# A change to a kernel

A Trainium2 kernel in raw Bass. Each change is traced through the code before it is run; then its result is given, and at the end why.

## The inputs

The reference program's inputs, by name, type and shape:

~~~text
x: float32 [8, 512, 256]
ctx_512: float32 [8, 1601, 128]
L0_attn_Wq: float32 [256, 16, 64]
L0_attn_Wkv_down: float32 [256, 64]
L0_attn_Wk_up: float32 [64, 16, 64]
L0_attn_Wv_up: float32 [64, 16, 64]
L0_attn_Wout: float32 [16, 64, 256]
L0_xattn_Wk: float32 [256, 256]
L0_xattn_bk: float32 [256]
L0_xattn_Wq: float32 [256, 256]
L0_xattn_bq: float32 [256]
L0_xattn_Wv: float32 [256, 256]
L0_xattn_bv: float32 [256]
L0_xattn_Wck: float32 [128, 256]
L0_xattn_bck: float32 [256]
L0_xattn_Wcq: float32 [256, 256]
L0_xattn_bcq: float32 [256]
L0_xattn_Wcv: float32 [128, 256]
L0_xattn_bcv: float32 [256]
L0_xattn_Wp: float32 [256, 256]
L0_xattn_bp: float32 [256]
L0_ffn_router_w: float32 [8, 256]
L0_ffn_router_b: float32 [8]
L0_ffn_experts_inter: float32 [7, 256, 1024]
L0_ffn_experts_out: float32 [7, 1024, 256]
~~~

## The kernel

This version passes the check below. Parts that the changes do not touch are left out, as marked.

~~~python
from contextlib import ExitStack
import concourse.bass as bass
from concourse import mybir
F32 = mybir.dt.float32
F32R = mybir.dt.float32r
BF16 = mybir.dt.bfloat16
I32 = mybir.dt.int32
U32 = mybir.dt.uint32
ALU = mybir.AluOpType
ACT = mybir.ActivationFunctionType
AX = mybir.AxisListType
P = 128
B, S, D = 8, 512, 256
DC = D // P
TT = S // P
H0, HD, LD = 16, 64, 64
PAIRS = H0 // 2
H1, HW = 16, 16
QUADS = H1 // 4
SC, CW = 1601, 128
SCP = SC + 1
CT = -(-SC // P)
LAST = SC - (CT - 1) * P
CH = TT + CT
NE, NX, FI = 8, 7, 1024
FC = FI // P
CAP = (B * S) // NE
SLOTS = NX * CAP
ROW = D + 4
FAR = 65536
WEIGHT_SLOTS = 2
MASKED = -1e30
EPS = 1e-5
RSQRT_SEED = 0x5F3759DF
# ... lines 35 to 38 left out
    def sb(self, name, shape, dt):
        return self.ctx.enter_context(self.nc.sbuf_tensor(name, shape, dt))
    def ps(self, name, shape, dt=F32):
        return self.ctx.enter_context(self.nc.psum_tensor(name, shape, dt))
    def sem(self, name):
        return self.ctx.enter_context(self.nc.semaphore(name))
class Chain:
    def __init__(self, engine, sem, first, passed=None):
        self.engine, self.sem, self.first, self.n, self.passed = engine, sem, first, 0, passed
    def link(self, ins, apart=False):
        self.n += 1
        ins.then_inc(self.sem, 1)
        self.engine.wait_ge(self.sem, self.first + self.n)
        if apart:
            self.engine.sem_inc(self.passed, 1)
def at_least(engine, sem, value):
    if not isinstance(value, int) or value > 0:
        engine.wait_ge(sem, value)
def wait_apart(engine, passed, sem, value):
    engine.wait_ge(sem, value)
    engine.sem_inc(passed, 1)
# ... lines 60 to 63 left out
def slotted_steps(engine, count, slots, body):
    for n in range(slots):
        body(n, n, slots)
    with engine.Fori(1, count // slots - 1) as m:
        for k in range(slots):
            body(m * slots + k, k, slots)
    for k in range(slots):
        body(count - slots + k, k, slots - 1 - k)
LN_LINKS = 14
def norm_stats(nc, chain, x, w):
    link = chain.link
    for t in range(TT):
        last = nc.vector.bn_stats(w["stats"][:, t, :], x[:, t, :])
    link(last, apart=True)
    for t in range(TT):
        last = nc.vector.bn_aggr(w["mv"][:, t, :], w["stats"][:, t, :])
    link(last)
def norm_root(nc, chain, w):
    link = chain.link
    var, y, a = w["var"][:, :], w["rstd"][:, :], w["newton"][:, :]
    link(nc.vector.tensor_scalar_add(var, w["mv"][:, :, 1], EPS))
    link(nc.vector.tensor_scalar(a.bitcast(I32), var.bitcast(I32), 1, None, ALU.logical_shift_right))
    link(nc.vector.tensor_scalar(y.bitcast(I32), a.bitcast(I32), -1.0, float(RSQRT_SEED), ALU.mult, ALU.add))
    for _ in range(3):
        link(nc.vector.scalar_tensor_tensor(out=a, in0=y, scalar=-0.5, in1=y, op0=ALU.mult, op1=ALU.mult))
        link(nc.vector.tensor_tensor(a, a, var, ALU.mult))
        link(nc.vector.scalar_tensor_tensor(out=y, in0=a, scalar=1.5, in1=y, op0=ALU.add, op1=ALU.mult))
def norm_apply(nc, x, xn, w):
    for t in range(TT):
        last = nc.vector.tensor_scalar(xn[:, t, :], x[:, t, :], w["mv"][:, t, 0:1], w["rstd"][:, t:t + 1],
                                       ALU.subtract, ALU.mult)
    return last
def layer_norm(nc, chain, x, xn, w, xn_free=None):
    n0 = chain.n
    norm_stats(nc, chain, x, w)
    norm_root(nc, chain, w)
    assert chain.n - n0 == LN_LINKS
    if xn_free:
        at_least(chain.engine, *xn_free)
    return norm_apply(nc, x, xn, w)
def ln_work(r, tag):
    return {"stats": r.sb(f"stats_{tag}", [P, TT, 6], F32), "mv": r.sb(f"mv_{tag}", [P, TT, 2], F32),
            "var": r.sb(f"var_{tag}", [P, TT], F32), "rstd": r.sb(f"rstd_{tag}", [P, TT], F32),
            "newton": r.sb(f"newton_{tag}", [P, TT], F32)}
# ... lines 108 to 111 left out
def transpose_tokens(nc, xn, ident, pT):
    for d in range(DC):
        for t in range(TT):
            last = nc.tensor.transpose(pT[:, d, t * P:(t + 1) * P], xn[:, t, d * P:(d + 1) * P], ident[:, :])
    return last
# ... lines 117 to 126 left out
        rw = r.sb("p_rw", [NE, D], F32)
# ... lines 128 to 212 left out
            nc.vector.tensor_copy(g["rwT"][:, :, :], pB[:, 2, 0:DC * NE].rearrange("p (c e) -> p c e", c=DC)).then_inc(rw_done, 1)
# ... lines 214 to 242 left out
                    last = nc.tensor.transpose(pB[:, n, q * LD:(q + 1) * LD], w[:, q * P:(q + 1) * P], g["ident"][0:LD, 0:LD])
# ... lines 244 to 246 left out
                last = nc.tensor.transpose(pB[:, 2, c * NE:(c + 1) * NE], rw[:, c * P:(c + 1) * P], g["ident"][0:NE, 0:NE])
# ... lines 248 to 268 left out
        K = 2
# ... lines 270 to 277 left out
        pT = r.ps("a_pT", [P, DC, S])
        pL = r.ps("a_pL", [P, S])
        pV = r.ps("a_pV", [P, TT, LD])
        pQ = r.ps("a_pQ", [P, 4, S])
        x_in, chain_s, xn_ready, tr_done, x_high, x_low = (r.sem(n) for n in (
            "a_x_in", "a_chain", "a_xn_ready", "a_tr_done", "a_x_high", "a_x_low"))
        lat_done, v_done, q_done, high, low, v_ready = (r.sem(n) for n in ("a_lat_done", "a_v_done", "a_q_done", "a_high", "a_low", "a_v_ready"))
        lat_out, passed = r.sem("a_lat_out"), r.sem("a_passed")
# ... lines 286 to 297 left out
            def batch(b, k, follow):
                wait_apart(sp, passed, low, b * JOBS + 1)
                wait_apart(sp, passed, v_ready, b + 1)
                sp.dma_start(g["lat_h"][b], lh[:, :].bitcast(F32)).then_inc(lat_out, 16)
                sp.dma_start(g["lat_l"][b], ll[:, :].bitcast(F32)).then_inc(lat_out, 16)
                sp.dma_start(g["lat_v"][b], v[:, :, :]).then_inc(lat_out, 16)
                for half in range(2):
                    wait_apart(sp, passed, low, b * JOBS + 1 + (half + 1) * HALF)
                    mine = slice(half * HALF, (half + 1) * HALF)
                    for src, dst in ((qh, g["q0h"]), (ql, g["q0l"])):
                        sp.dma_start(dst[bass.ds(b * PAIRS + half * HALF, HALF)].rearrange("q p n -> p q n"),
                                     src[:, mine, :].bitcast(F32)).then_inc(q_out[half], 16)
                    if half == 0 and follow >= 2:
                        wait_apart(sp, passed, xn_ready, b + 2)
                        load_x(b + 2)
# ... lines 313 to 336 left out
            def batch(b, k, follow):
                chain = Chain(dve, chain_s, (b + 1) * LN_LINKS, passed)
                at_least(dve, lat_out, b * 48)
                dve.wait_ge(high, b * JOBS + 1)
                nc.vector.tensor_tensor(ll[:, :], pL[0:LD, :], lh[0:LD, :].bitcast(F32), ALU.subtract).then_inc(low, 1)
                for q in range(PAIRS):
                    if q in NORM_AT and follow:
                        norm_part(b + 1, chain, NORM_AT.index(q))
                    if q == TURN_AT and follow:
                        split_x(b + 1, 1 - k)
                    if q % HALF == 0:
                        at_least(dve, q_out[q // HALF], b * 32)
                    dve.wait_ge(high, b * JOBS + q + 2)
                    nc.vector.tensor_tensor(ql[:, q, :], pQ[:, q % 4, :], qh[:, q, :].bitcast(F32), ALU.subtract).then_inc(low, 1)
# ... lines 351 to 358 left out
            def batch(b, k, follow):
                at_least(act, lat_out, b * 48)
                act.wait_ge(lat_done, b + 1)
                nc.scalar.activation(lh[:, :], pL[:, :], ACT.Copy).then_inc(high, 1)
                act.wait_ge(v_done, b + 1)
                nc.scalar.activation(v[:, :, :], pV[:, :, :], ACT.Copy).then_inc(v_ready, 1)
                for q in range(PAIRS):
                    if q == TURN_AT and follow:
                        turned(b + 1, 1 - k)
                    if q % HALF == 0:
                        at_least(act, q_out[q // HALF], b * 32)
                    act.wait_ge(q_done, b * PAIRS + q + 1)
                    nc.scalar.activation(qh[:, q, :], pQ[:, q % 4, :], ACT.Copy).then_inc(high, 1)
# ... lines 372 to 379 left out
            def batch(b, k, follow):
                pe.wait_ge(x_low, b * DC + DC)
                at_least(pe, low, b * JOBS - JOBS + 1)
                for d in range(DC):
                    last = three_passes(nc, pL[:, :], (g["ddh"][:, d, :, :], g["ddl"][:, d, :, :]), (xh[k][:, d, :], xl[k][:, d, :]),
                                        d == 0, d == DC - 1)
                last.then_inc(lat_done, 1)
                at_least(pe, v_ready, b)
                for t in range(TT):
                    for d in range(DC):
                        toks = slice(t * P, (t + 1) * P)
                        last = three_passes(nc, pV[:, t, :], (xh[k][:, d, toks], xl[k][:, d, toks]),
                                            (g["ddh"][:, d, 0, :], g["ddl"][:, d, 0, :]), d == 0, d == DC - 1)
                last.then_inc(v_done, 1)
                for q in range(PAIRS):
                    if q == TURN_AT and follow:
                        turn(b + 1)
                    at_least(pe, low, b * JOBS + q - 2 if q >= 4 else b * JOBS + q - 3)
                    for d in range(DC):
                        cols = slice(q * P, (q + 1) * P)
                        last = three_passes(nc, pQ[:, q % 4, :], (g["wth"][:, d, cols], g["wtl"][:, d, cols]),
                                            (xh[k][:, d, :], xl[k][:, d, :]), d == 0, d == DC - 1)
                    last.then_inc(q_done, 1)
            slotted_steps(pe, B, K, batch)
def latent_attention(nc, g):
    with ExitStack() as ctx:
        r = Resources(nc, ctx)
        K = 4
# ... lines 408 to 421 left out
        FAR = 3.0e38
# ... lines 423 to 427 left out
        KZ = 2
        q_in = [r.sem(f"b_q_in_{k}") for k in range(K)]
        row_in = [r.sem(f"b_row_in_{k}") for k in range(2)]
        stored = [r.sem(f"b_stored_{k}") for k in range(KZ)]
# ... lines 432 to 438 left out
        PIECES = 4
        ADDS = TT - 1
        MAXIMA = [("both", t) for t in range(2)] + [("one", t, h) for t in range(2, TT) for h in range(2)]
        TURN = ("turn",)
# ... lines 443 to 569 left out
            def store(it, k):
                act.wait_ge(z_ready, it + 1)
                act.dma_start(g["z0"][it], z[k % KZ][:, :]).then_inc(stored[k % KZ], 16)
# ... lines 573 to 608 left out
                    nc.tensor.transpose(pM[0:2 * TT, slot, 0:P], negm[k][:, :], g["ident"][:, :]).then_inc(job_done, 1)
# ... lines 610 to 667 left out
def cross_stage(nc, g, i):
    with ExitStack() as ctx:
# ... lines 670 to 673 left out
        xnT = r.sb("c_xnT", [P, DC, S], F32)
# ... lines 675 to 682 left out
        pO = r.ps("c_pO", [P, TT, D])
        pT = r.ps("c_pT", [P, DC, S])
        pJ = r.ps("c_pJ", [P, 4, 512])
        z_in, x_in, c_in, chain_s, ones_set = (r.sem(n) for n in ("c_z_in", "c_x_in", "c_c_in", "c_chain", "c_ones_set"))
        o_done, xn_ready, tr_done, xnT_ready = (r.sem(n) for n in ("c_o_done", "c_xn_ready", "c_tr_done", "c_xnT_ready"))
        job_done, high, low, vals, ctr = (r.sem(n) for n in ("c_job_done", "c_high", "c_low", "c_vals", "c_ctr"))
        keys_out, cvals_out, vals_out, passed = (r.sem(n) for n in ("c_keys_out", "c_cvals_out", "c_vals_out", "c_passed"))
# ... lines 690 to 761 left out
        def _(pool):
            nc.gpsimd.memset(vx[:, :, :, HW:2 * HW], 1.0).then_inc(ones_set, 1)
        @block.scalar
        def _(act):
            def batch(b):
                for n, job in enumerate(jobs):
# ... lines 768 to 777 left out
                    if job[0] in ("key", "split"):
# ... lines 779 to 783 left out
                        if job[0] == "key":
                            lo, wd = NCOL[job[2]]
                            dst, src, bias = ch[:, job[1], lo:lo + wd], pJ[:, n % 4, 0:wd], g["bias_col"][:, 3, job[1]:job[1] + 1]
                        else:
                            dst, src, bias = sh[:, job[1], job[2], :], pJ[:, n % 4, :], g["bias_col"][:, job[1], job[2]:job[2] + 1]
# ... lines 789 to 791 left out
        def _(dve):
            dve.wait_ge(ones_set, 1)
            def batch(b):
                chain = Chain(dve, chain_s, b * (LN_LINKS + 1), passed)
# ... lines 796 to 811 left out
                for n, job in enumerate(jobs):
                    if n in NORM_AT:
                        norm_part(NORM_AT.index(n))
                    if job[0] in ("key", "split"):
                        at_least(dve, high, b * NSPL + count("split", n + 1))
                        if job[0] == "key":
                            lo, wd = NCOL[job[2]]
                            dst, hi_, src, bias = (cl[:, job[1], lo:lo + wd], ch[:, job[1], lo:lo + wd], pJ[:, n % 4, 0:wd],
                                                   g["bias_col"][:, 3, job[1]:job[1] + 1])
                        else:
                            dst, hi_, src, bias = (sl[:, job[1], job[2], :], sh[:, job[1], job[2], :], pJ[:, n % 4, :],
# ... lines 823 to 825 left out
                    if job[0] in ("cval", "val"):
# ... lines 827 to 830 left out
                        for a in range(2):
# ... lines 832 to 834 left out
                            rows = LAST if job[0] == "cval" and tile == CT - 1 else P
# ... lines 836 to 842 left out
        def _(pe):
            def batch(b):
                for n, job in enumerate(jobs):
# ... lines 846 to 852 left out
                    if job[0] == "ctx":
                        for q in range(4):
                            t = job[1] * 4 + q
                            if t < CT:
                                rows = P if t < CT - 1 else LAST
                                last = nc.tensor.transpose(slot[:, q * P:q * P + rows], c[0:rows, t, :], g["ident"][0:rows, 0:rows])
# ... lines 859 to 872 left out
                    if job[0] == "cval":
                        for a in range(2):
                            t = 2 * job[1] + a
                            if t < CT:
                                rows = P if t < CT - 1 else LAST
# ... lines 878 to 886 left out
                    if job[0] == "split":
                        wt = g[("xWq", "xWk", "xWcq")[job[1]]]
# ... lines 889 to 900 left out
def mixed_attention(nc, g):
    with ExitStack() as ctx:
        r = Resources(nc, ctx)
        K = 3
# ... lines 905 to 910 left out
        part = [r.sb(f"d_part_{k}", [P, 4 * TT, 4], F32) for k in range(K)]
# ... lines 912 to 919 left out
        RISES, FAR = 4, 3.0e38
# ... lines 921 to 927 left out
        in_self, in_cross, in_v, self_row, cross_row, stored = (
# ... lines 929 to 954 left out
        before, between, after = {}, {}, {}
        first, last_of = {}, {}
        FAMILY = {"both": "self", "leap": "cross", "tail": "cross"}
        def add(job, at):
# ... lines 959 to 973 left out
        for it in range(STEPS):
# ... lines 975 to 997 left out
        def _(sp):
# ... lines 999 to 1043 left out
        def _(pool):
# ... lines 1045 to 1065 left out
        def _(dve):
# ... lines 1067 to 1138 left out
        def _(act):
            def copy_sums(it, cross):
# ... lines 1141 to 1143 left out
                nc.scalar.activation(y[:, cross, :], pY[:, :], ACT.Copy).then_inc(y_ready, 1)
            def positive_part(number):
                x = rises[number]
                act.wait_ge(job_done, number + 1)
                if x >= RISES:
                    (_, t, j, a), at = jobs[rise_jobs[x - RISES]]
                    act.wait_ge(job_read, reads[place[("leap", t, j, a), at]] + 1)
                nc.scalar.activation(rise[:, x % RISES, :], pM[:, number % RING, :], ACT.Relu).then_inc(risen, 1)
            for it in range(STEPS):
                for c in range(CH):
                    _, _, lo, n = chunk(c)
                    for j in range(2):
                        act.wait_ge(st_done, (it * CH + c) * 2 + j + 1)
                        nc.scalar.activation(prob[0:n, prob_slot(it, c), 2 * j:2 * j + 2, lo:S], pS[0:n, j, :, lo:S], ACT.Exp,
                                             scale=HW ** -0.5).then_inc(exp_done, 1)
# ... lines 1159 to 1168 left out
        def _(pe):
            def half(a, rows):
                return slice(a * 64, a * 64 + rows)
            def make(number):
# ... lines 1173 to 1178 left out
                if kind == "both":
# ... lines 1180 to 1210 left out
                elif kind == "turn" and job[1] == 0:
                    pe.wait_ge(job_read, reads[last_of["self", at]] + 1)
                    nc.tensor.transpose(pM[0:SELF, slot, 0:P], negm[k][:, 0:SELF], g["ident"][:, :]).then_inc(job_done, 1)
                elif kind == "turn":
                    pe.wait_ge(comb, at + 1)
                    nc.tensor.transpose(pM[0:SELF, slot, 0:P], negm[k][:, SELF:2 * SELF], g["ident"][:, :]).then_inc(job_done, 1)
                else:
                    cross = job[1]
                    pe.wait_ge(y_ready, 2 * at + cross + 1)
                    for t in range(TT):
                        last = nc.tensor.transpose(pM[:, slot, t * P:(t + 1) * P], y[:, cross, t * P:(t + 1) * P], g["ident"][:, :])
# ... lines 1222 to 1253 left out
                for c in range(CH):
                    scores(it, c, 0)
                    for number in before[it, c]:
                        make(number)
                    scores(it, c, 1)
                    for number in between[it, c]:
                        make(number)
                    if c > 0:
                        values(it, c - 1)
                    elif it > 0:
                        values(it - 1, CH - 1)
                    for number in after[it, c]:
                        make(number)
            values(STEPS - 1, CH - 1)
            for number in closing:
                make(number)
# ... lines 1270 to 1484 stand in the diff
    sp.dma_start(g["wo"][k][:, :, :], i["wo"][e].rearrange("(c p) d -> p c d", p=P)).then_inc(g["weights_in"][k], 16)
def expert_stage(nc, g, i):
    with ExitStack() as ctx:
        r = Resources(nc, ctx)
        K = WEIGHT_SLOTS
        CTT = CAP // P
        wi, wo, weights_in = g["wi"], g["wo"], g["weights_in"]
        rows = [r.sb(f"f_rows_{k}", [P, CTT, ROW], F32) for k in range(K)]
        y = [r.sb(f"f_y_{k}", [P, CTT, D], F32) for k in range(K)]
        wih, wil = (r.sb(f"f_{n}", [P, DC, FI], F32R) for n in ("wih", "wil"))
        woh, wol = (r.sb(f"f_{n}", [P, FC, D], F32R) for n in ("woh", "wol"))
        xh, xl = (r.sb(f"f_{n}", [P, DC, CAP], F32R) for n in ("xh", "xl"))
        hh, hl = (r.sb(f"f_{n}", [P, FC, CAP], F32R) for n in ("hh", "hl"))
        pT = r.ps("f_pT", [P, DC, CAP])
        pH = r.ps("f_pH", [P, 4, CAP])
        pO = r.ps("f_pO", [P, CTT, D])
        rows_in = [r.sem(f"f_rows_in_{k}") for k in range(K)]
        wi_high, wi_low, wo_high, wo_low, x_high, x_low, h_high, h_low = (r.sem(f"f_{n}") for n in (
            "wi_high", "wi_low", "wo_high", "wo_low", "x_high", "x_low", "h_high", "h_low"))
        tr_done, h_done, o_done, y_ready, added = (r.sem(n) for n in ("f_tr_done", "f_h_done", "f_o_done", "f_y_ready", "f_added"))
        passed = r.sem("f_passed")
        block = ctx.enter_context(nc.Block())
        SPLIT_WO = 2
        def experts(engine, body):
            for k in range(K):
                body(k, k, True)
            with engine.Fori(1, NX // K) as m:
                for k in range(K):
                    body(m * K + k, k, True)
            body(NX - 1, 0, False)
        @block.sync
        def _(sp):
            def load_rows(e, k):
                sp.dma_start(rows[k][:, :, :], g["slot_rows"][bass.ds(e * CAP, CAP)].rearrange("(t p) c -> p t c", p=P)).then_inc(rows_in[k], 16)
            def body(e, k):
                wait_apart(sp, passed, wo_low, e - K + 1)
                load_weights(sp, g, i, e, k)
                wait_apart(sp, passed, added, (e - K + 1) * 16 * CTT)
# ... lines 1523 to 1525 left out
            with sp.Fori(1, NX // K) as m:
                for k in range(K):
                    body(m * K + k, k)
            body(NX - 1, 0)
            sp.wait_ge(added, NX * 16 * CTT)
        @block.tensor
        def _(pe):
            def turn(e, k):
                pe.wait_ge(rows_in[k], (e // K) * 16 + 16)
                at_least(pe, x_low, e * DC)
                for d in range(DC):
                    for t in range(CTT):
                        last = nc.tensor.transpose(pT[:, d, t * P:(t + 1) * P], rows[k][:, t, d * P:(d + 1) * P], g["ident"][:, :])
                last.then_inc(tr_done, 1)
            turn(0, 0)
            def body(e, k, follow):
                pe.wait_ge(wi_low, e + 1)
                pe.wait_ge(x_low, e * DC + DC)
                for f in range(FC):
                    at_least(pe, h_low, e * FC + f - 3)
                    for d in range(DC):
                        cols = slice(f * P, (f + 1) * P)
# ... lines 1548 to 1553 left out
                for t in range(CTT):
                    if t == CTT - 1 and follow:
                        turn(e + 1, 1 - k)
                    for f in range(FC):
                        toks = slice(t * P, (t + 1) * P)
                        last = three_passes(nc, pO[:, t, :], (hh[:, f, toks], hl[:, f, toks]), (woh[:, f, :], wol[:, f, :]),
                                            f == 0, f == FC - 1)
                last.then_inc(o_done, 1)
            experts(pe, body)
        @block.scalar
        def _(act):
            def split_wi(e, k):
                act.wait_ge(weights_in[k], (e // K) * 32 + 32)
                at_least(act, h_done, e * FC)
                nc.scalar.activation(wih[:, :, :], wi[k][:, :, :], ACT.Copy).then_inc(wi_high, 1)
            def split_x(e):
                act.wait_ge(tr_done, e + 1)
                for d in range(DC):
                    nc.scalar.activation(xh[:, d, :], pT[:, d, :], ACT.Copy).then_inc(x_high, 1)
            split_wi(0, 0)
            split_x(0)
            def body(e, k, follow):
                for f in range(FC):
                    if f == SPLIT_WO:
                        at_least(act, o_done, e)
                        nc.scalar.activation(woh[:, :, :], wo[k][:, :, :], ACT.Copy).then_inc(wo_high, 1)
                    act.wait_ge(h_done, e * FC + f + 1)
                    if f == 0:
                        at_least(act, o_done, e)
# ... lines 1583 to 1588 left out
        def _(dve):
            def split_wi(e, k):
                dve.wait_ge(wi_high, e + 1)
                nc.vector.tensor_tensor(wil[:, :, :], wi[k][:, :, :], wih[:, :, :].bitcast(F32), ALU.subtract).then_inc(wi_low, 1)
            def split_x(e):
                for d in range(DC):
                    dve.wait_ge(x_high, e * DC + d + 1)
                    nc.vector.tensor_tensor(xl[:, d, :], pT[:, d, :], xh[:, d, :].bitcast(F32), ALU.subtract).then_inc(x_low, 1)
            split_wi(0, 0)
            split_x(0)
            def body(e, k, follow):
                for f in range(FC):
                    if f == SPLIT_WO:
                        dve.wait_ge(wo_high, e + 1)
                        nc.vector.tensor_tensor(wol[:, :, :], wo[k][:, :, :], woh[:, :, :].bitcast(F32), ALU.subtract).then_inc(wo_low, 1)
                    dve.wait_ge(h_high, e * FC + f + 1)
                    nc.vector.scalar_tensor_tensor(out=hl[:, f, :], in0=pH[:, f % 4, :], scalar=0.0, in1=hh[:, f, :].bitcast(F32),
                                                   op0=ALU.max, op1=ALU.subtract).then_inc(h_low, 1)
# ... lines 1607 to 1609 left out
                dve.wait_ge(o_done, e + 1)
# ... lines 1611 to 1616 left out
        def _(pool):
            def body(e, k, follow):
                pool.wait_ge(y_ready, e + 1)
                at_least(pool, added, e * 16 * CTT)
                pool.sem_inc(passed, 1)
                for t in range(CTT):
                    pool.indirect_dma_start(
                        out=i["out"].rearrange("b s d -> (b s) d"),
                        out_offset=bass.IndirectOffsetOnAxis(ap=rows[k][:, t, D + 1:D + 2].bitcast(U32), axis=0),
                        in_=y[k][:, t, :], in_offset=None, bounds_check=B * S - 1, oob_is_err=False,
                        compute_op=ALU.add).then_inc(added, 16)
# ... lines 1628 to 1642 left out
            "ident": r.sb("ident", [P, P], F32), "identb": r.sb("identb", [P, P], BF16),
# ... lines 1644 to 1646 left out
            "before": r.sb("before", [P, P], BF16), "onesb": r.sb("onesb", [P, P], BF16), "ones": r.sb("ones", [P, P], F32),
            "tok": r.sb("tok", [P, TT], I32), "slot0": r.sb("slot0", [P, TT, NE], I32), "prio": r.sb("prio", [P, TT, NE], I32),
            "bias_col": r.sb("bias_col", [P, 4, DC], F32), "bias_row": r.sb("bias_row", [P, 3, D], F32),
            "router_bias": r.sb("router_bias", [P, NE], F32), "rwT": r.sb("rwT", [P, DC, NE], F32),
            "wp": r.sb("wp", [P, DC, D], F32),
            "x_res": r.sb("x_res", [P, B * TT * D], F32),
# ... lines 1653 to 1697 left out
~~~

## The check

Each version is built for the chip and then run in the instruction-level simulator with its race detector on. The run must end, and the outputs must be finite and agree with the reference within bounds. A version can fail by a data race, a semaphore race, a deadlock, NaN or inf, wrong values, a read of memory that it has not written, or a refusal by the build. The simulator fills memory that was never written with NaN and refuses most reads of bytes that still belong to an earlier tile. The race detector takes semaphore waits and drains, with what follows from them, as order. Queue order serves between TensorE's matmuls and transposes, except in the row-tile case below; on another engine it does not order a compute instruction's write after an earlier compute instruction's read, whatever the distance. It also counts as data races, when nothing orders them, two engines on one PSUM bank and 32-partition quadrant, reads included; two matmuls from different row tiles of one tiling mode into one bank and quadrant; and two Pool instructions in which different Q7 cores both read or both write the same 16 partitions, the cores being counted from each operand's start partition. A wait on an engine's compute instruction covers its earlier compute instructions. Most reads of SBUF or PSUM bytes last written under another tensor's name are refused, padding included.

## Change 1, to the kernel above

~~~diff
--- before.py
+++ after.py
@@ -1270,215 +1270,288 @@
 def route_stage(nc, g, i):
     with ExitStack() as ctx:
         r = Resources(nc, ctx)
-        K = 2
-        z = [r.sb(f"e_z_{k}", [P, TT, D], F32) for k in range(K)]
-        zT = r.sb("e_zT", [P, DC, S], F32)
-        x = [r.sb(f"e_x_{k}", [P, TT, D], F32) for k in range(K)]
-        rows = [r.sb(f"e_rows_{k}", [P, 2, TT, ROW], F32) for k in range(K)]
+        GROUPS = ((0,), (1, 2), (3, 4), (5, 6), (7,))
+        NG, GB = len(GROUPS), 2
+        GT = GB * TT
+        KZ, KT, KR, KX = 4, 2, 3, 2
+        z = [r.sb(f"e_z_{k}", [P, TT, D], F32) for k in range(KZ)]
+        zT = [r.sb(f"e_zT_{k}", [P, DC, S], F32) for k in range(KT)]
+        x = [r.sb(f"e_x_{k}", [P, GT, D], F32) for k in range(KX)]
+        rows = [r.sb(f"e_rows_{k}", [P, 2, GT, ROW], F32) for k in range(KR)]
         xnT = r.sb("e_xnT", [P, DC, S], F32)
-        o = r.sb("e_o", [P, TT, D], F32)
-        w = ln_work(r, "e")
-        def small(name, dt=F32, shape=(P, TT, NE)):
+        stats, mv = r.sb("e_stats", [P, GT, 6], F32), r.sb("e_mv", [P, GT, 2], F32)
+        var, rstd, newton = (r.sb(f"e_{n}", [P, GT], F32) for n in ("var", "rstd", "newton"))
+        def small(name, dt=F32, shape=(P, GT, NE)):
             return r.sb(f"e_{name}", list(shape), dt)
         lg, wt, rest, eq, s1, s2, gt, both, where, pick = (small(n) for n in (
             "lg", "wt", "rest", "eq", "s1", "s2", "gt", "both", "where", "pick"))
         mask = small("mask", BF16)
-        run = small("run", BF16, (P, TT + 1, NE))
-        top, tot, noop = (small(n, F32, (P, TT)) for n in ("top", "tot", "noop"))
-        idx = [small(f"idx_{k}", I32, (P, 2, TT)) for k in range(K)]
-        pO = r.ps("e_pO", [P, TT, D])
+        run = small("run", BF16, (P, GT + 1, NE))
+        top, tot, noop = (small(n, F32, (P, GT)) for n in ("top", "tot", "noop"))
+        idx = [small(f"idx_{k}", I32, (P, 2, GT)) for k in range(KR)]
+        pO = [r.ps(f"e_pO_{k}", [P, TT, D]) for k in range(KT)]
         pT = r.ps("e_pT", [P, DC, S])
-        pZ = r.ps("e_pZ", [P, DC, S])
-        pL = r.ps("e_pL", [P, TT, NE])
-        pC = r.ps("e_pC", [P, TT, NE])
-        z_in = [r.sem(f"e_z_in_{k}") for k in range(K)]
-        front_chain, back_chain, pad_set, o_done, xn_ready, tr_done, xnT_ready = (r.sem(n) for n in (
-            "e_front_chain", "e_back_chain", "e_pad_set", "e_o_done", "e_xn_ready", "e_tr_done", "e_xnT_ready"))
-        lg_done, lg_ready, ex_ready, mask_ready, pos_done, copied, sent_ready, o_ready, sent, stored = (r.sem(n) for n in (
-            "e_lg_done", "e_lg_ready", "e_ex_ready", "e_mask_ready", "e_pos_done", "e_copied", "e_sent_ready", "e_o_ready",
+        pL = r.ps("e_pL", [P, GT, NE])
+        pC = r.ps("e_pC", [P, GT, NE])
+        z_in = [r.sem(f"e_z_in_{k}") for k in range(KZ)]
+        chain_sem, pad_set, turned, taken, o_done, x_ready, xn_ready = (r.sem(n) for n in (
+            "e_chain", "e_pad_set", "e_turned", "e_taken", "e_o_done", "e_x_ready", "e_xn_ready"))
+        lg_done, lg_ready, ex_ready, mask_ready, pos_done, copied, sent_ready, out_ready, sent, stored = (r.sem(n) for n in (
+            "e_lg_done", "e_lg_ready", "e_ex_ready", "e_mask_ready", "e_pos_done", "e_copied", "e_sent_ready", "e_out_ready",
             "e_sent", "e_stored"))
-        zt_done, zT_ready, passed = r.sem("e_zt_done"), r.sem("e_zT_ready"), r.sem("e_passed")
+        passed = r.sem("e_passed")
         block = ctx.enter_context(nc.Block())
-        FRONT_LINKS, BACK_LINKS = LN_LINKS + 1, 36
-        def over_tiles(a):
-            return a.unsqueeze(2).broadcast_to([P, TT, NE])
+        def tiles(b):
+            for batches_of in GROUPS:
+                if b in batches_of:
+                    j = batches_of.index(b)
+                    return slice(j * TT, (j + 1) * TT)
+        def group_of(b):
+            return next(n for n in range(NG) if b in GROUPS[n])
+        def through(n):
+            return GROUPS[n][-1] + 1 if n >= 0 else 0
+        uses = [("z", 0)] + [("z", b + 1) for b in GROUPS[0]]
+        for n in range(NG):
+            if n + 1 < NG:
+                uses += [("z", b + 1) for b in GROUPS[n + 1] if b + 1 < B]
+            uses += [("n", b) for b in GROUPS[n]]
+        use = {key: n for n, key in enumerate(uses)}
         @block.sync
         def _(sp):
-            def load(b, k):
+            def load(b):
                 for q in range(QUADS):
-                    sp.dma_start(z[k][:, :, q * 4 * HW:(q + 1) * 4 * HW],
-                                 g["z1"][b * QUADS + q].rearrange("p (t n) -> p t n", t=TT)).then_inc(z_in[k], 16)
-            for k in range(K):
-                load(k, k)
+                    sp.dma_start(z[b % KZ][:, :, q * 4 * HW:(q + 1) * 4 * HW],
+                                 g["z1"][b * QUADS + q].rearrange("p (t n) -> p t n", t=TT)).then_inc(z_in[b % KZ], 16)
+            def reload(b):
+                wait_apart(sp, passed, turned, use["z", b - KZ] + 1)
+                load(b)
+            def store(n):
+                wait_apart(sp, passed, out_ready, n + 1)
+                for b in GROUPS[n]:
+                    sp.dma_start(i["out"][b].rearrange("(t p) d -> p t d", p=P), x[n % KX][:, tiles(b), :]).then_inc(stored, 16)
+            for b in range(KZ):
+                load(b)
             for k in range(WEIGHT_SLOTS):
                 load_weights(sp, g, i, k, k)
-            def batch(b, k, follow):
-                if follow >= 2:
-                    wait_apart(sp, passed, zt_done, b + 1)
-                    load(b + 2, k)
-                wait_apart(sp, passed, o_ready, b + 1)
-                sp.dma_start(i["out"][b].rearrange("(t p) d -> p t d", p=P), o[:, :, :]).then_inc(stored, 16)
-            slotted_steps(sp, B, K, batch)
+            for b in range(KZ, B - 1):
+                reload(b)
+            store(0)
+            reload(B - 1)
+            for n in range(1, NG):
+                store(n)
             sp.wait_ge(stored, B * 16)
         @block.scalar
         def _(act):
             def copy_z(b):
-                act.wait_ge(zt_done, b + 1)
-                at_least(act, o_done, b)
+                act.wait_ge(turned, use["z", b] + 1)
+                at_least(act, o_done, b - KT + 1)
                 for d in range(DC):
-                    nc.scalar.activation(zT[:, d, :], pZ[:, d, :], ACT.Copy).then_inc(zT_ready, 1)
-            for b in range(2):
-                copy_z(b)
-            def batch(b, k, follow):
-                act.wait_ge(tr_done, b + 1)
+                    nc.scalar.activation(zT[b % KT][:, d, :], pT[:, d, :], ACT.Copy).then_inc(taken, 1)
+            def copy_xn(b):
+                act.wait_ge(turned, use["n", b] + 1)
+                at_least(act, lg_done, b)
                 for d in range(DC):
-                    nc.scalar.activation(xnT[:, d, :], pT[:, d, :], ACT.Copy).then_inc(xnT_ready, 1)
-                if follow >= 2:
-                    copy_z(b + 2)
-                act.wait_ge(lg_ready, b + 1)
-                nc.scalar.activation(wt[:, :, :], lg[:, :, :], ACT.Exp).then_inc(ex_ready, 1)
-            slotted_steps(act, B, K, batch)
+                    nc.scalar.activation(xnT[:, d, :], pT[:, d, :], ACT.Copy).then_inc(taken, 1)
+            def exponentials(n):
+                act.wait_ge(lg_ready, n + 1)
+                nt = len(GROUPS[n]) * TT
+                nc.scalar.activation(wt[:, 0:nt, :], lg[:, 0:nt, :], ACT.Exp).then_inc(ex_ready, 1)
+            copy_z(0)
+            for b in GROUPS[0]:
+                copy_z(b + 1)
+            for n in range(NG):
+                ahead = [b + 1 for b in GROUPS[n + 1] if b + 1 < B] if n + 1 < NG else []
+                for b in ahead[:1]:
+                    copy_z(b)
+                if n > 0:
+                    exponentials(n - 1)
+                for b in ahead[1:]:
+                    copy_z(b)
+                for b in GROUPS[n]:
+                    copy_xn(b)
+            exponentials(NG - 1)
         @block.vector
         def _(dve):
             V = nc.vector
             nc.vector.memset(run[:, :, :], 0.0)
-            for k in range(K):
+            for k in range(KR):
                 last = nc.vector.memset(rows[k][:, :, :, D + 2:ROW], 0.0)
             last.then_inc(pad_set, 1)
             dve.wait_ge(pad_set, 1)
-            def front(b, k):
-                chain = Chain(dve, front_chain, b * FRONT_LINKS, passed)
-                dve.wait_ge(o_done, b + 1)
-                chain.link(V.tensor_tensor(x[k][:, :, :].rearrange("p t d -> p (t d)"), pO[:, :, :].rearrange("p t d -> p (t d)"),
-                                           g["x_res"][:, bass.ds(b * (TT * D), TT * D)], ALU.add))
-                layer_norm(nc, chain, x[k], rows[k][:, 0, :, 0:D], w,
-                           xn_free=(sent, (b - K + 1) * 16 * 2 * TT)).then_inc(xn_ready, 1)
-                assert chain.n == FRONT_LINKS
-            front(0, 0)
-            def batch(b, k, follow):
-                if follow:
-                    front(b + 1, 1 - k)
-                chain = Chain(dve, back_chain, b * BACK_LINKS, passed)
-                link = chain.link
-                dve.wait_ge(xn_ready, b + 1)
-                dve.wait_ge(lg_done, b + 1)
-                link(V.tensor_tensor(lg[:, :, :], pL[:, :, :], g["router_bias"][:, :].unsqueeze(1).broadcast_to([P, TT, NE]), ALU.add))
-                link(V.tensor_reduce(top[:, :], lg[:, :, :], AX.X, ALU.max))
-                V.tensor_tensor(lg[:, :, :], lg[:, :, :], over_tiles(top[:, :]), ALU.subtract).then_inc(lg_ready, 1)
-                dve.wait_ge(ex_ready, b + 1)
-                link(V.tensor_reduce(tot[:, :], wt[:, :, :], AX.X, ALU.add))
-                link(V.reciprocal(tot[:, :], tot[:, :]))
-                link(V.tensor_tensor(wt[:, :, :], wt[:, :, :], over_tiles(tot[:, :]), ALU.mult))
+            chain = Chain(dve, chain_sem, 0, passed)
+            link = chain.link
+            def front(n):
+                xs, nt = x[n % KX], len(GROUPS[n]) * TT
+                at_least(dve, stored, through(n - KX) * 16)
+                for b in GROUPS[n]:
+                    dve.wait_ge(o_done, b + 1)
+                    V.tensor_tensor(xs[:, tiles(b), :].rearrange("p t d -> p (t d)"), pO[b % KT][:, :, :].rearrange("p t d -> p (t d)"),
+                                    g["x_res"][:, b * (TT * D):(b + 1) * (TT * D)], ALU.add).then_inc(x_ready, 1)
+                    dve.wait_ge(x_ready, b + 1)
+                    for t in range(tiles(b).start, tiles(b).stop):
+                        last = V.bn_stats(stats[:, t, :], xs[:, t, :])
+                link(last, apart=True)
+                for t in range(nt):
+                    last = V.bn_aggr(mv[:, t, :], stats[:, t, :])
+                link(last)
+                v, y, a = var[:, 0:nt], rstd[:, 0:nt], newton[:, 0:nt]
+                link(V.tensor_scalar_add(v, mv[:, 0:nt, 1], EPS))
+                link(V.tensor_scalar(a.bitcast(I32), v.bitcast(I32), 1, None, ALU.logical_shift_right))
+                link(V.tensor_scalar(y.bitcast(I32), a.bitcast(I32), -1.0, float(RSQRT_SEED), ALU.mult, ALU.add))
+                for _ in range(3):
+                    link(V.scalar_tensor_tensor(out=a, in0=y, scalar=-0.5, in1=y, op0=ALU.mult, op1=ALU.mult))
+                    link(V.tensor_tensor(a, a, v, ALU.mult))
+                    link(V.scalar_tensor_tensor(out=y, in0=a, scalar=1.5, in1=y, op0=ALU.add, op1=ALU.mult))
+                at_least(dve, sent, through(n - KR) * 16 * 2 * TT)
+                for b in GROUPS[n]:
+                    for t in range(tiles(b).start, tiles(b).stop):
+                        last = V.tensor_scalar(rows[n % KR][:, 0, t, 0:D], xs[:, t, :], mv[:, t, 0:1], rstd[:, t:t + 1],
+                                               ALU.subtract, ALU.mult)
+                    last.then_inc(xn_ready, 1)
+            def back(n):
+                gb = len(GROUPS[n])
+                nt = gb * TT
+                xs, rw, ix = x[n % KX], rows[n % KR], idx[n % KR]
+                def part(a):
+                    return a[:, 0:nt, :]
+                def flat(a):
+                    return a[:, 0:nt]
+                def over(a):
+                    return a.unsqueeze(2).broadcast_to([P, nt, NE])
+                def by_batch(a):
+                    return a[:, 0:nt, :].rearrange("p (g t) n -> p g t n", t=TT)
+                def each_batch(a):
+                    return a[:, :, :].unsqueeze(1).broadcast_to([P, gb, TT, NE])
+                dve.wait_ge(xn_ready, GROUPS[n][-1] + 1)
+                dve.wait_ge(lg_done, GROUPS[n][-1] + 1)
+                link(V.tensor_tensor(part(lg), part(pL), g["router_bias"][:, :].unsqueeze(1).broadcast_to([P, nt, NE]), ALU.add))
+                link(V.tensor_reduce(flat(top), part(lg), AX.X, ALU.max))
+                V.tensor_tensor(part(lg), part(lg), over(flat(top)), ALU.subtract).then_inc(lg_ready, 1)
+                dve.wait_ge(ex_ready, n + 1)
+                link(V.tensor_reduce(flat(tot), part(wt), AX.X, ALU.add))
+                link(V.reciprocal(flat(tot), flat(tot)))
+                link(V.tensor_tensor(part(wt), part(wt), over(flat(tot)), ALU.mult))
                 src = wt
-                for n, sel in enumerate((s1, s2)):
-                    m = rows[k][:, n, :, D]
-                    link(V.tensor_reduce(m, src[:, :, :], AX.X, ALU.max))
-                    link(V.tensor_tensor(eq[:, :, :], src[:, :, :], over_tiles(m), ALU.is_equal))
-                    link(V.tensor_tensor(eq[:, :, :], eq[:, :, :], g["prio"][:, :, :], ALU.mult))
-                    link(V.tensor_reduce(top[:, :], eq[:, :, :], AX.X, ALU.max))
-                    link(V.tensor_tensor(sel[:, :, :], eq[:, :, :], over_tiles(top[:, :]), ALU.is_equal))
-                    if n == 0:
-                        link(V.scalar_tensor_tensor(out=rest[:, :, :], in0=sel[:, :, :], scalar=-2.0, in1=wt[:, :, :],
+                for c, sel in enumerate((s1, s2)):
+                    m = rw[:, c, 0:nt, D]
+                    link(V.tensor_reduce(m, part(src), AX.X, ALU.max))
+                    link(V.tensor_tensor(part(eq), part(src), over(m), ALU.is_equal))
+                    link(V.tensor_tensor(by_batch(eq), by_batch(eq), each_batch(g["prio"]), ALU.mult))
+                    link(V.tensor_reduce(flat(top), part(eq), AX.X, ALU.max))
+                    link(V.tensor_tensor(part(sel), part(eq), over(flat(top)), ALU.is_equal))
+                    if c == 0:
+                        link(V.scalar_tensor_tensor(out=part(rest), in0=part(sel), scalar=-2.0, in1=part(wt),
                                                     op0=ALU.mult, op1=ALU.add))
                         src = rest
-                link(V.tensor_tensor(both[:, :, :], s1[:, :, :], s2[:, :, :], ALU.add))
-                link(V.tensor_scalar(gt[:, :, :], wt[:, :, :], 0.0, None, ALU.is_gt))
-                link(V.tensor_tensor(mask[:, :, :], both[:, :, :], gt[:, :, :], ALU.mult))
-                link(V.tensor_copy(run[:, 0, :], run[:, TT, :]))
-                for t in range(TT):
+                link(V.tensor_tensor(part(both), part(s1), part(s2), ALU.add))
+                link(V.tensor_scalar(part(gt), part(wt), 0.0, None, ALU.is_gt))
+                link(V.tensor_tensor(part(mask), part(both), part(gt), ALU.mult))
+                if n > 0:
+                    link(V.tensor_copy(run[:, 0, :], run[:, len(GROUPS[n - 1]) * TT, :]))
+                for t in range(nt):
                     ins = V.tensor_tensor(run[:, t + 1, :], run[:, t, :], mask[:, t, :], ALU.add)
-                    if t == TT - 1:
+                    if t == nt - 1:
                         ins.then_inc(mask_ready, 1)
-                        dve.wait_ge(mask_ready, b + 1)
+                        dve.wait_ge(mask_ready, n + 1)
                     else:
                         link(ins)
-                link(V.tensor_tensor(noop[:, :], both[:, :, NX], wt[:, :, NX], ALU.mult))
-                at_least(dve, stored, b * 16)
-                for t in range(TT):
-                    last = V.scalar_tensor_tensor(out=o[:, t, :], in0=rows[k][:, 0, t, 0:D], scalar=noop[:, t:t + 1],
-                                                  in1=x[k][:, t, :], op0=ALU.mult, op1=ALU.add)
-                last.then_inc(o_ready, 1)
-                for n in range(2):
-                    last = V.tensor_copy(rows[k][:, n, :, D + 1].bitcast(I32), g["tok"][:, :])
-                link(last)
-                link(V.tensor_scalar_add(g["tok"][:, :], g["tok"][:, :], float(S)))
-                dve.wait_ge(pos_done, b + 1)
-                link(V.tensor_scalar(eq[:, :, :], pC[:, :, :], float(CAP), None, ALU.is_lt))
-                link(V.tensor_tensor(eq[:, :, :], eq[:, :, :], gt[:, :, :], ALU.mult))
-                link(V.tensor_tensor(where[:, :, :], pC[:, :, :], g["slot0"][:, :, :], ALU.add))
-                link(V.tensor_tensor(where[:, :, :], where[:, :, :], eq[:, :, :], ALU.mult))
-                link(V.tensor_scalar_add(where[:, :, :], where[:, :, :], float(FAR)))
-                for n, sel in enumerate((s1, s2)):
-                    link(V.tensor_tensor(pick[:, :, :], where[:, :, :], sel[:, :, :], ALU.mult))
-                    link(V.tensor_reduce(top[:, :], pick[:, :, :], AX.X, ALU.add))
-                    ins = V.tensor_copy(idx[k][:, n, :], top[:, :])
-                    if n == 0:
+                link(V.tensor_tensor(flat(noop), both[:, 0:nt, NX], wt[:, 0:nt, NX], ALU.mult))
+                for t in range(nt):
+                    last = V.scalar_tensor_tensor(out=xs[:, t, :], in0=rw[:, 0, t, 0:D], scalar=noop[:, t:t + 1],
+                                                  in1=xs[:, t, :], op0=ALU.mult, op1=ALU.add)
+                last.then_inc(out_ready, 1)
+                for b in GROUPS[n]:
+                    for c in range(2):
+                        last = V.tensor_copy(rw[:, c, tiles(b), D + 1].bitcast(I32), g["tok"][:, :])
+                    link(last)
+                    link(V.tensor_scalar_add(g["tok"][:, :], g["tok"][:, :], float(S)))
+                dve.wait_ge(pos_done, n + 1)
+                link(V.tensor_scalar(part(eq), part(pC), float(CAP), None, ALU.is_lt))
+                link(V.tensor_tensor(part(eq), part(eq), part(gt), ALU.mult))
+                link(V.tensor_tensor(by_batch(where), by_batch(pC), each_batch(g["slot0"]), ALU.add))
+                link(V.tensor_tensor(part(where), part(where), part(eq), ALU.mult))
+                link(V.tensor_scalar_add(part(where), part(where), float(FAR)))
+                for c, sel in enumerate((s1, s2)):
+                    link(V.tensor_tensor(part(pick), part(where), part(sel), ALU.mult))
+                    link(V.tensor_reduce(flat(top), part(pick), AX.X, ALU.add))
+                    ins = V.tensor_copy(ix[:, c, 0:nt], flat(top))
+                    if c == 0:
                         link(ins)
                     else:
                         ins.then_inc(sent_ready, 1)
-                        dve.wait_ge(sent_ready, b + 1)
-                assert chain.n == BACK_LINKS, chain.n
-            slotted_steps(dve, B, K, batch)
+                        dve.wait_ge(sent_ready, n + 1)
+            front(0)
+            for n in range(NG):
+                if n + 1 < NG:
+                    front(n + 1)
+                back(n)
         @block.tensor
         def _(pe):
-            def turn_z(b, k):
-                pe.wait_ge(z_in[k], (b // K) * (16 * QUADS) + 16 * QUADS)
-                at_least(pe, zT_ready, b * DC)
+            def turn_z(b):
+                pe.wait_ge(z_in[b % KZ], (b // KZ + 1) * (16 * QUADS))
+                at_least(pe, taken, use["z", b] * DC)
                 for d in range(DC):
                     for t in range(TT):
-                        last = nc.tensor.transpose(pZ[:, d, t * P:(t + 1) * P], z[k][:, t, d * P:(d + 1) * P], g["ident"][:, :])
-                last.then_inc(zt_done, 1)
+                        last = nc.tensor.transpose(pT[:, d, t * P:(t + 1) * P], z[b % KZ][:, t, d * P:(d + 1) * P], g["ident"][:, :])
+                last.then_inc(turned, 1)
             def output(b):
-                pe.wait_ge(zT_ready, b * DC + DC)
-                at_least(pe, front_chain, (b - 1) * FRONT_LINKS + 1)
+                if b + 1 < B:
+                    turn_z(b + 1)
+                pe.wait_ge(taken, (use["z", b] + 1) * DC)
+                at_least(pe, x_ready, b - KT + 1)
                 for t in range(TT):
                     for d in range(DC):
-                        last = nc.tensor.matmul(pO[:, t, :], zT[:, d, t * P:(t + 1) * P], g["wp"][:, d, :],
+                        last = nc.tensor.matmul(pO[b % KT][:, t, :], zT[b % KT][:, d, t * P:(t + 1) * P], g["wp"][:, d, :],
                                                 start=d == 0, stop=d == DC - 1)
                 last.then_inc(o_done, 1)
-            def logits(b, k):
+            def logits(b):
+                n = group_of(b)
                 pe.wait_ge(xn_ready, b + 1)
-                at_least(pe, xnT_ready, b * DC)
-                transpose_tokens(nc, rows[k][:, 0, :, 0:D], g["ident"], pT).then_inc(tr_done, 1)
-                pe.wait_ge(xnT_ready, b * DC + DC)
-                at_least(pe, lg_ready, b)
+                at_least(pe, taken, use["n", b] * DC)
+                transpose_tokens(nc, rows[n % KR][:, 0, tiles(b), 0:D], g["ident"], pT).then_inc(turned, 1)
+                pe.wait_ge(taken, (use["n", b] + 1) * DC)
+                at_least(pe, lg_ready, n)
                 for t in range(TT):
                     for d in range(DC):
-                        last = nc.tensor.matmul(pL[:, t, :], xnT[:, d, t * P:(t + 1) * P], g["rwT"][:, d, :],
+                        last = nc.tensor.matmul(pL[:, tiles(b).start + t, :], xnT[:, d, t * P:(t + 1) * P], g["rwT"][:, d, :],
                                                 start=d == 0, stop=d == DC - 1)
                 last.then_inc(lg_done, 1)
-            def positions(b):
-                pe.wait_ge(mask_ready, b + 1)
-                for t in range(TT):
+            def positions(n):
+                pe.wait_ge(mask_ready, n + 1)
+                for t in range(len(GROUPS[n]) * TT):
                     nc.tensor.matmul(pC[:, t, :], g["before"][:, :], mask[:, t, :], start=True, stop=False)
                     last = nc.tensor.matmul(pC[:, t, :], g["onesb"][:, :], run[:, t, :], start=False, stop=True)
                 last.then_inc(pos_done, 1)
-            turn_z(0, 0)
-            output(0)
-            turn_z(1, 1)
-            def batch(b, k, follow):
-                if follow:
-                    output(b + 1)
-                logits(b, k)
-                if not (isinstance(b, int) and b == 0):
-                    positions(b - 1)
-                if follow >= 2:
-                    turn_z(b + 2, k)
-            slotted_steps(pe, B, K, batch)
-            positions(B - 1)
+            turn_z(0)
+            for b in GROUPS[0]:
+                output(b)
+            for n in range(NG):
+                if n + 1 < NG:
+                    for b in GROUPS[n + 1]:
+                        output(b)
+                if n > 0:
+                    positions(n - 1)
+                for b in GROUPS[n]:
+                    logits(b)
+            positions(NG - 1)
         @block.gpsimd
         def _(pool):
-            def batch(b, k, follow):
-                wait_apart(pool, passed, xn_ready, b + 1)
-                nc.gpsimd.tensor_copy(rows[k][:, 1, :, 0:D], rows[k][:, 0, :, 0:D]).then_inc(copied, 1)
-                pool.wait_ge(sent_ready, b + 1)
-                wait_apart(pool, passed, copied, b + 1)
-                for n in range(2):
-                    for t in range(TT):
-                        pool.indirect_dma_start(
-                            out=g["slot_rows"], out_offset=bass.IndirectOffsetOnAxis(ap=idx[k][:, n, t:t + 1].bitcast(U32), axis=0),
-                            in_=rows[k][:, n, t, :], in_offset=None, bounds_check=SLOTS - 1, oob_is_err=False).then_inc(sent, 16)
-            slotted_steps(pool, B, K, batch)
+            def twice(n):
+                for b in GROUPS[n]:
+                    wait_apart(pool, passed, xn_ready, b + 1)
+                    nc.gpsimd.tensor_copy(rows[n % KR][:, 1, tiles(b), 0:D], rows[n % KR][:, 0, tiles(b), 0:D]).then_inc(copied, 1)
+            twice(0)
+            for n in range(NG):
+                if n + 1 < NG:
+                    twice(n + 1)
+                wait_apart(pool, passed, sent_ready, n + 1)
+                wait_apart(pool, passed, copied, GROUPS[n][-1] + 1)
+                for b in GROUPS[n]:
+                    for c in range(2):
+                        for t in range(tiles(b).start, tiles(b).stop):
+                            pool.indirect_dma_start(
+                                out=g["slot_rows"], out_offset=bass.IndirectOffsetOnAxis(ap=idx[n % KR][:, c, t:t + 1].bitcast(U32), axis=0),
+                                in_=rows[n % KR][:, c, t, :], in_offset=None, bounds_check=SLOTS - 1, oob_is_err=False).then_inc(sent, 16)
             pool.wait_ge(sent, B * 16 * 2 * TT)
 def load_weights(sp, g, i, e, k):
     sp.dma_start(g["wi"][k][:, :, :], i["wi"][e].rearrange("(c p) f -> p c f", p=P)).then_inc(g["weights_in"][k], 16)
~~~

### Trace

1. The hunk rewrites `route_stage`.
 - Constants: `GROUPS = ((0,), (1, 2), (3, 4), (5, 6), (7,))`, KZ=4, KT=2, KR=3, KX=2.
 - SBUF: four z, two zT, two x of 8 tiles, three rows and idx of 8 tiles. `o` is gone and the output forms in x.
 - PSUM: pO twice, pT for both z and xn transposes, pZ gone, pL and pC of 8 tiles.
 - Semaphores: `turned`, `taken`, `x_ready`, `out_ready` and one `chain_sem` replace the older ones. `sent` and `stored` stay single.
 - SP: static loads, reloads and group stores.
 - ACT: `copy_z`, `copy_xn`, `exponentials`.
 - DVE: `front(n)`, `back(n)`, with `front(n + 1)` before `back(n)`.
 - PE: `output`, `logits`, `positions`.
 - Pool: `twice(n + 1)`, then the scatters of group n.

2. PSUM sizes. Each pO is 4*256*4 = 4096 bytes, 2 banks, so two take 4. pT takes 2. pL and pC take 256 bytes each, at most one bank apiece. The total is at most 8 banks.

3. SBUF. z takes 16 KiB, zT 8, x 16 and xnT 4, and rows take 3*16640 = 49920 bytes, with a few KiB of small tensors: about 97 KiB. The expert stage holds rows 8.1, y 8, wih/wil 16, woh/wol 16, xh/xl 8 and hh/hl 32, about 88 KiB. Growth over that peak is about 9 KiB. The full global total cannot be formed from the printed lines; the visible large parts are x_res 32 KiB and, by their use, wi and wo 32 KiB. Nothing shown nears 208 KiB.

4. Do PE and ACT agree on the order of pT? `uses` gives z0:0, z1:1, z2:2, z3:3, n0:4, z4:5, z5:6, n1:7, n2:8, z6:9, z7:10, n3:11, n4:12, n5:13, n6:14, n7:15. PE turns z0, z1 (inside output(0)), z2, z3, n0, z4, z5, n1, n2, z6, z7, n3, and onward: the same list. ACT copies in that order too. Each turn waits for `taken` at use*2, closing the overwrite of pT.

5. zT and pO reuse. `copy_z(2)` waits for `o_done` 1, so zT[0] is free. `output(2)` waits for `x_ready` 1, so pO[0] has been read. For b=7 the waits are 6 and 6. xnT is guarded by `at_least(act, lg_done, b)`.

6. z loads. Load 4 waits for `turned` 1, load 5 for 2, load 6 for 3, load 7 for 4. Each slot has its own `z_in`. The PE wait for z4 is 128, and those loads begin only after PE has passed 64 on that slot. This is exact.

7. Can it deadlock? In PE's trip n=1, output(4) needs z5 copied, and ACT first runs exponentials(0), which needs `lg_ready` 1. DVE gives that in back(0) after logits(0), which PE has already issued, before it waits for `pos_done` 1. Load 7 waits behind store(0), whose `out_ready` 1 also comes before the `pos_done` wait. In trip n=3, output(7) needs `x_ready` 6 from front(3), which needs o_done 6 and 7, stored 48 and sent 128. All have earlier sources. The last trip needs positions(3), then logits(7). No cycle appears.

8. DVE values. With n>0, the run copy takes `run[:, len(GROUPS[n - 1]) * TT, :]`: index 4 for n=1, 8 for n=2 to 4. Before it writes run or mask, back(n-1) has passed `pos_done` n, so PE has finished with them. tok advances per batch. `by_batch` and `each_batch` match in shape with three free dimensions. The in-place update of xs has elementwise equal input and output.

9. Is `stored` exact? front(2) waits for 16. It precedes back(1), so `out_ready` 2 is not given and only store(0) can be issued. front(3) waits for 48, with only batches 0 to 2 stored. front(4) waits for 80, with batches 0 to 4. Each wait needs every increment issued by then.

10. Is `sent` exact in the same way? The wait is `at_least(dve, sent, through(n - KR) * 16 * 2 * TT)`. front(0) to front(2) wait for nothing. front(3) waits for through(0)*128 = 128. DVE order before it is front(0), front(1), back(0), front(2), back(1), front(3). back(1) has given `sent_ready` 2. Pool then passes `wait_apart(pool, passed, sent_ready, n + 1)` for n=1 and issues group 1's 16 scatters, worth 256.

11. Does anything keep group 1 behind completion of group 0? Pool waits on `sent_ready`, `copied` and `xn_ready`, and on `sent` only at the end. DVE has no positive `sent` wait before front(3). So 8 scatters of group 0 and 16 of group 1 may be in flight together, all adding 16 to the same semaphore, and 128 can be reached with parts of both.

12. Could the Pool queue order these increments? The Trainium skill, on DMA semaphores, says that two DMAs in flight sharing one semaphore can fill each other's count. Its page also says that nothing orders DMAs across the 16 engines, and that completion on one issuing queue is no substitute. So the queue does not close it. The removed version waited for (b-1)*128 in front(b), before back(b-1), so only batches 0 to b-2 were issued: an exact count. The third rows slot opened a lag of one group.

13. Consequence at front(3). rows[0] is rewritten by `V.tensor_scalar(rows[n % KR][:, 0, t, 0:D], ...)` while a group 0 scatter may still read it. front(4) waits for 384 while groups 0 to 2 may have contributed 640, and rewrites rows[1]. The idx slots and the Pool copy depend on the same wait. The root is the ambiguous wait, with a possible data race behind it.

14. Other new accesses. pL is guarded by `at_least(pe, lg_ready, n)`, and PE finishes each tile's two matmuls before starting the next. x[n%2] is written after step 9's wait. wt is rewritten after `lg_ready` n+1, later on DVE than all linked reads of back(n-1). No further fault was found.

15. Weighing. Shapes, pT rotation, space shown and progress close. The first fault met is the `sent` wait of 128 in front(3), which different scatters' increments can meet on any schedule where the groups overlap, and no line excludes that. The overwrite of rows is secondary, since it comes behind that wait. The forecast is a semaphore race on `sent`.

Verdict before the run: it fails with a semaphore race (chance of passing: 14 in 100).

### Result

The version failed with a semaphore race.

~~~text
SemaphoreRace: DVE (I-32545) waits for semaphore $237 e_sent >= 128, which can be met by Pool (I-33293) (incremented it to 16), Pool (I-33296) (incremented it to 32), Pool (I-33299) (incremented it to 48), Pool (I-33302) (incremented it to 64), Pool (I-33305) (incremented it to 80), Pool (I-33308) (incremented it to 96), Pool (I-33311) (incremented it to 112), Pool (I-33314) (incremented it to 128) and also by Pool (I-33351) (incremented it to 272), Pool (I-33354) (incremented it to 288), Pool (I-33357) (incremented it to 304), Pool (I-33360) (incremented it to 320), Pool (I-33363) (incremented it to 336), Pool (I-33366) (incremented it to 352), Pool (I-33369) (incremented it to 368), Pool (I-33372) (incremented it to 384): on hardware the wait may pass after either.
~~~

## Trying a fix

Steps 10 to 12 found it: DVE's `e_sent >= 128` in front(3) can count group 0's eight Pool scatters or group 1's, listed at 272 to 384. A repair must order group 1 after group 0's completion; a Pool wait does so without new semaphores, as `added` already has.

~~~diff
--- before.py
+++ after.py
@@ -1547,4 +1547,6 @@
                 wait_apart(pool, passed, sent_ready, n + 1)
                 wait_apart(pool, passed, copied, GROUPS[n][-1] + 1)
+                if n > 0:
+                    wait_apart(pool, passed, sent, through(n - 1) * 16 * 2 * TT)
                 for b in GROUPS[n]:
                     for c in range(2):
~~~

Before group n, Pool now waits for exactly all increments issued so far: 128, 384, 640, 896. Later increments therefore follow those that front(3) and front(4) count, and both rows slots are free when rewritten. The new wait needs only scatters already issued, so it adds no cycle, and all three slots remain. A second fault hidden behind the first message is the main risk, but the other counts and reuses recounted close. Chance of passing: 87 in 100.

The patched version passed the check.

The run confirms the Pool wait in the simulator; the patched version was not run on a chip. It cures the fault but adds more order than needed: group 2's scatters wait for group 1's although their slots differ, so the overlap of scatters of neighbouring groups is given up. That a repair "must" order group 1 after group 0's completion is too strict: one `sent` semaphore per rows slot, each awaited at its own count, would name the DMAs too and keep that overlap. With the one semaphore kept, the waits before groups 1 and 2 make the counts of `front(3)` and `front(4)` exact; those before groups 3 and 4 are not needed for it, since `back(3)` and `back(4)` release these groups after `front(4)`. The message lists batch 2's eight scatters, at 272 to 384; group 1's sixteen run from 144 to 384.

## Why change 1 failed

A wait for a count names its DMAs when every other increment is ordered after the wait or after the increments that it counts. Before the change, `(b - K + 1) * 16 * 2 * TT` was awaited before `back(b-1)` released another batch's scatters. By the Trainium skill's DMA page, which step 12 cites, a chip could be harmed (not run): `rows[0]` could be overwritten while a group 0 scatter still reads it.

The trace in hindsight. Steps 10 to 12 decided it.

Step 7 is false in "output(4) needs z5 copied". `output(4)` waits for `(use["z", 4] + 1) * DC` = 12, which is z4's copy, and its `turn_z(5)` also needs 12. z5's copy is first needed by `logits(1)`, at 14. The conclusion of no cycle survives.

The peak in step 3 leaned on the expert stage alone, other stages being partly left out. The patched version still rewrites rows at the point of step 13, but the counted scatters are now complete by then, so that hazard is closed. The patch does not touch the `pT` order or the x, zT and pO rotation, so its pass supports steps 4, 5 and 9 in the simulator.

To carry over. When a change lets more DMAs on a shared semaphore be issued before a wait on it, list every DMA that can have been issued by then. If there are more than the threshold counts, and nothing orders the extra ones after the wait or after the counted ones, the wait does not name its DMAs.
